# A change to a kernel

A Trainium2 kernel in raw Bass. Each change is traced through the code before it is run; then its result is given, and at the end why.

## The inputs

From the reference program:

~~~python
kernel_name = 'mk_prb_d2_jaxref_r8_5d7f11'
~~~

The reference program's inputs, by name, type and shape:

~~~text
L0_attn_X: float32 [1, 1024, 256]
L0_attn_Wq: float32 [256, 256]
L0_attn_Wk: float32 [256, 256]
L0_attn_Wv: float32 [256, 256]
L0_attn_Wo: float32 [256, 256]
L0_ffn_up_weight: float32 [1024, 256]
L0_ffn_down_weight: float32 [256, 1024]
L0_ffn_up_scale: float32 [1024]
L0_ffn_down_scale: float32 [256]
L0_ffn_output_scale: float32 [1]
L1_attn_wq_sem: float32 [256, 1024]
L1_attn_wk_sem: float32 [256, 1024]
L1_attn_wq_geo: float32 [256, 1024]
L1_attn_wk_geo: float32 [256, 1024]
L1_attn_wv: float32 [256, 2048]
L1_attn_wo: float32 [2048, 256]
L1_attn_gate_logit: float32 [16]
L1_ffn_gate_w: float32 [32, 256]
L1_ffn_gate_up_proj: float32 [32, 192, 256]
L1_ffn_down_proj: float32 [32, 256, 96]
L1_ffn_shared_gate_w: float32 [512, 256]
L1_ffn_shared_up_w: float32 [512, 256]
L1_ffn_shared_down_w: float32 [256, 512]
L1_ffn_shared_expert_gate_w: float32 [1, 256]
~~~

## The kernel

This version passes the check below. Parts that the changes do not touch are left out, as marked.

~~~python
from contextlib import ExitStack
import concourse.bass as bass
from concourse import mybir
F32 = mybir.dt.float32
F32R = mybir.dt.float32r
BF16 = mybir.dt.bfloat16
U32 = mybir.dt.uint32
I32 = mybir.dt.int32
ALU = mybir.AluOpType
ACT = mybir.ActivationFunctionType
AX_X = mybir.AxisListType.X
P = 128
T = 1024
D = 256
KT = D // P
NT = T // P
CH = 512
NC = T // CH
# ... lines 19 to 23 left out
GH = 4
# ... lines 25 to 33 left out
DV = 128
NE = 32
TOPK = 4
# ... lines 37 to 39 left out
HPI = 2
ROUNDS = H1 // HPI
SLOTS = P // 2
# ... lines 43 to 48 left out
MAX_TILES = T // SLOTS
# ... lines 50 to 65 left out
def build(nc, d):
    with ExitStack() as ctx:
# ... lines 68 to 71 left out
        mask_bf = sb("mask_bf", [P, P], BF16)
# ... lines 73 to 75 left out
        bank = ctx.enter_context(nc.psum_tensor("bank", [P, 8, CH], F32))
# ... lines 77 to 115 left out
class Norm:
# ... lines 117 to 130 left out
    def on_vector(self, dve, src, out, before=lambda j: None):
        nc, n = self.nc, 0
        for j in range(NT):
            before(j)
            nc.vector.bn_stats(self.stats[:, j, :], src[:, j, :]).then_inc(self.step, 1)
# ... lines 136 to 139 left out
        nc.vector.tensor_scalar(self.var[:], self.mv[:, :, 1], EPS, None, ALU.add).then_inc(self.step, 1)
# ... lines 141 to 144 left out
        nc.vector.tensor_tensor(self.r1[:], self.r0[:], self.r0[:], ALU.mult).then_inc(self.step, 1)
        dve.wait_ge(self.step, n + 2)
        nc.vector.tensor_tensor(self.r2[:], self.r1[:], self.var[:], ALU.mult).then_inc(self.step, 1)
        dve.wait_ge(self.step, n + 3)
        nc.vector.tensor_scalar(self.r3[:], self.r2[:], -0.5, 1.5, ALU.mult, ALU.add).then_inc(self.step, 1)
        dve.wait_ge(self.step, n + 4)
        nc.vector.tensor_tensor(self.rstd[:], self.r0[:], self.r3[:], ALU.mult).then_inc(self.step, 1)
        dve.wait_ge(self.step, n + 5)
        for j in range(NT):
            nc.vector.tensor_scalar(out[:, j, :], src[:, j, :], self.mv[:, j, 0:1], self.rstd[:, j:j + 1],
                                    ALU.subtract, ALU.mult).then_inc(self.step, 1)
# ... lines 156 to 161 left out
        for which, dst, rows in (("q", q, QK_ROWS), ("k", k, QK_ROWS + 2)):
            sp.dma_start(dst[h * STACK:h * STACK + rows, :].bitcast(F32), rope_scratch[which][2 * pair + h]
                         ).then_inc(loaded, 16)
def project_layer0(nc, d, ctx, sb, bank, x, room, xT_hi, xT_lo, ident, ident_bf, mask_bf, halves, v_all, rope_scratch,
                   q_buf, k_buf, rot_room, early):
    sem = Semaphores(nc, ctx, "a_")
    def buf(name, shape, dt=F32):
        return sb("a_" + name, shape, dt, on=ctx)
# ... lines 170 to 205 left out
    with nc.Block() as block:
# ... lines 207 to 235 left out
        def _(act):
            norm.on_scalar(act)
            act.wait_ge(w_in, 16)
            nc.scalar.copy(w_hi[:], w[:]).then_inc(w_hi_done, 1)
            for c in range(KT):
                for n in range(NC):
                    act.wait_ge(transposed, c * NC + n + 1)
                    nc.scalar.copy(xT_hi[:, c, n * CH:(n + 1) * CH], bank[:, c * NC + n, :]).then_inc(xT_hi_done, 1)
# ... lines 244 to 246 left out
            for m in range(4):
                act.wait_ge(rope_step, STEPS * (m + 1))
                nc.scalar.copy(part_hi[:, m, :], rot[m % 2][:]).then_inc(rot_hi_done, 1)
# ... lines 250 to 264 left out
        def _(dve):
            dve.wait_ge(x_in, 16)
            norm.on_vector(dve, x, xn)
            for c in range(KT):
                for n in range(NC):
                    dve.wait_ge(xT_hi_done, c * NC + n + 1)
                    cols = slice(n * CH, (n + 1) * CH)
                    nc.vector.tensor_tensor(xT_lo[:, c, cols], bank[:, c * NC + n, :],
                                            xT_hi[:, c, cols].bitcast(F32), ALU.subtract).then_inc(xT_lo_done, 1)
            dve.wait_ge(const_in, 48)
            nc.vector.tensor_copy(ident_bf[:], ident[:]).then_inc(consts, 1)
            nc.vector.tensor_copy(mask_bf[:], mask[:]).then_inc(consts, 1)
            nc.vector.tensor_copy(halves[:].rearrange("p a f c -> p (a f) c"), halves_raw).then_inc(consts, 1)
            dve.wait_ge(table_in, 32)
            for m in range(4):
# ... lines 280 to 287 left out
                nc.vector.tensor_tensor(prod[0][:], even, (cos if half == 0 else sin)[:], ALU.mult).then_inc(rope_step, 1)
                nc.vector.tensor_tensor(prod[1][:], odd, (sin if half == 0 else cos)[:], ALU.mult).then_inc(rope_step, 1)
# ... lines 290 to 292 left out
                nc.vector.tensor_tensor(rot[m % 2][:], prod[0][:], prod[1][:],
                                        ALU.subtract if half == 0 else ALU.add).then_inc(rope_step, 1)
            for n in range(NU):
# ... lines 296 to 300 left out
                if n % 2:
                    dve.wait_ge(hid_hi_done, n + 1)
                    nc.vector.tensor_tensor(hid_lo[c][:, u, :], hid[n % NH][:], hid_hi[c][:, u, :].bitcast(F32),
                                            ALU.subtract).then_inc(hid_lo_done[1], 1)
            for n in range(NT):
# ... lines 306 to 310 left out
                nc.vector.tensor_tensor(scaled[n % 2][:], bank[:, 4 + n % 4, 0:D], down_scale[:],
                                        ALU.mult).then_inc(down_scaled, 1)
                dve.wait_ge(down_scaled, n + 1)
                nc.vector.scalar_tensor_tensor(x[:, n, :], scaled[n % 2][:], out_scale[:, 0:1], x[:, n, :],
                                               ALU.mult, ALU.add).then_inc(x_added, 1)
        @block.gpsimd
        def _(pool):
            nc.gpsimd.memset(v_all[:], 1.0).then_inc(v_cleared, 1)
            pool.wait_ge(w_hi_done, 1)
            nc.gpsimd.tensor_tensor(w_lo[:], w[:], w_hi[:].bitcast(F32), ALU.subtract).then_inc(w_lo_done, 1)
            for m in range(4):
                pool.wait_ge(rot_hi_done, m + 1)
                nc.gpsimd.tensor_tensor(part_lo[:, m, :], rot[m % 2][:], part_hi[:, m, :].bitcast(F32),
                                        ALU.subtract).then_inc(rot_lo_done, 1)
            for n in range(0, NU, 2):
                c, u = n // UT, n % UT
                pool.wait_ge(hid_hi_done, n + 1)
                nc.gpsimd.tensor_tensor(hid_lo[c][:, u, :], hid[n % NH][:],
                                        hid_hi[c][:, u, :].bitcast(F32), ALU.subtract).then_inc(hid_lo_done[0], 1)
# ... lines 330 to 385 left out
def attend_layer0(nc, ctx, sb, bank, ident, half_ident, half_mask, v_all, rope_scratch, heads_hi, heads_lo, q_buf, k_buf,
                  room, pair_in, zeros, moe):
    sem = Semaphores(nc, ctx, "b_")
    def buf(name, shape, dt=F32):
        return sb("b_" + name, shape, dt, on=ctx)
    NPR = H0 // 2
    NB = len(q_buf)
# ... lines 393 to 459 left out
    with nc.Block() as block:
        @block.sync
        def _(sp):
            for p in range(NPR):
                sp.wait_ge(maxed, (p + 1) * RING)
                for part, src in enumerate((shift_hi, shift_lo)):
                    for h in range(2):
                        row = h * STACK + QK_ROWS + part
                        dst = q_buf[p % NB][row:row + 1, :].rearrange("o (i q) -> o i q", i=NT)
# ... lines 469 to 479 left out
        def _(pool):
            for g in range(NG):
                for c in range(NC):
                    pool.wait_ge(heads_hi_done, g * NC + c + 1)
                    cols = slice(c * CH, (c + 1) * CH)
                    nc.gpsimd.tensor_tensor(heads_lo[:, g, cols], mean, heads_hi[:, g, cols].bitcast(F32),
                                            ALU.subtract).then_inc(heads_lo_done, 1)
        @block.scalar
        def _(act):
            for name, at in ordered(exp_steps(0.5) + shift_steps(0) + chain_steps("high", 0.4)):
# ... lines 490 to 504 left out
                else:
# ... lines 506 to 508 left out
                    nc.scalar.copy(heads_hi[:, g, c * CH:(c + 1) * CH], mean).then_inc(heads_hi_done, 1)
        @block.vector
        def _(dve):
            for name, at in ordered(max_steps(0.6) + shift_steps(0.1) + chain_steps("take", 0.06)
                                    + chain_steps("invert", 0.14) + chain_steps("divide", 0.22)
                                    + chain_steps("average", 0.3)):
                if name == "max":
# ... lines 516 to 519 left out
                    nc.vector.tensor_reduce(maxes[:, p % 2, c, :, i], bank[:, first:first + 2, 0:w], AX_X, ALU.max,
# ... lines 521 to 525 left out
                elif name == "shift":
                    p = at
                    dve.wait_ge(shift_hi_done, p + 1)
                    nc.vector.tensor_tensor(shift_lo[:, p % 2, :], bank[0:2 * NT, S_BANK + slot_of(p, RING - 1), 0:P],
                                            shift_hi[:, p % 2, :].bitcast(F32), ALU.subtract).then_inc(maxed, 1)
                else:
# ... lines 532 to 540 left out
                    elif name == "divide":
                        dve.wait_ge(inverted, e + 1)
                        nc.vector.tensor_tensor(means, means, inv[:].rearrange("p (b o) -> p b o", o=1)
                                                .to_broadcast([P, CH // SQ, DH0]), ALU.mult).then_inc(divided, 1)
# ... lines 545 to 550 left out
        def _(pe):
# ... lines 552 to 562 left out
            pieces = [(at, "mix", place) for place, at in MIX_PLACE.items()]
            for name, at in ordered(max_steps(0) + shift_steps(-0.2) + exp_steps(0) + pieces):
# ... lines 565 to 583 left out
                elif name == "shift":
# ... lines 585 to 612 left out
                else:
# ... lines 614 to 619 left out
                    for h in range(GH):
                        n, col = PLACE[j, c]
                        src = probs(g * GH + h, n)[:, col:col + end - first]
                        last = nc.tensor.matmul(bank[32 * h:32 * h + 32, O_BANK, first - c * CH:end - c * CH],
                                                v_all[:, j, g * GH + h, :], src, start=(j == 0),
# ... lines 625 to 627 left out
def join_layer0(nc, d, ctx, sb, bank, x, ident, heads_hi, heads_lo, xT_hi, xT_lo, acc, moe, early):
    sem = Semaphores(nc, ctx, "c_")
    def buf(name, shape, dt=F32):
        return sb("c_" + name, shape, dt, on=ctx)
    NR = NE + 2
# ... lines 633 to 647 left out
        sem(n) for n in ("routed", "logitsT_out", "l_transposed", "logits_out"))
    gate_exp, gate_step, gate_transposed, gateT_done = (
        sem(n) for n in ("gate_exp", "gate_step", "gate_transposed", "gateT_done"))
    with nc.Block() as block:
# ... lines 652 to 659 left out
        def _(act):
            act.wait_ge(early["wo_in"], 16)
            nc.scalar.copy(wo_hi[:], wo[:]).then_inc(w_hi_done, 1)
            act.wait_ge(w_in, 16)
            nc.scalar.copy(wr_hi[:], wr[:]).then_inc(w_hi_done, 1)
            norm.on_scalar(act)
            for k in range(KT):
                for c in range(NC):
                    act.wait_ge(x_transposed, k * NC + c + 1)
                    nc.scalar.copy(acc[:, k, c * CH:(c + 1) * CH], bank[:, k * NC + c, :]).then_inc(acc_done, 1)
            for k in range(KT):
                for c in range(NC):
                    act.wait_ge(n_transposed, k * NC + c + 1)
                    nc.scalar.copy(xT_hi[:, k, c * CH:(c + 1) * CH], bank[:, 4 + k * NC + c, :]
                                   ).then_inc(xT_hi_done, 1)
            for c in range(NC):
                act.wait_ge(routed, c + 1)
                nc.scalar.copy(logitsT[:, c * CH:(c + 1) * CH], bank[0:NR, c, :]).then_inc(logitsT_out, 1)
            act.wait_ge(logits_out, 1)
            nc.scalar.activation(ez[:], logits[:, :, NE], ACT.Exp, scale=-1.0).then_inc(gate_exp, 1)
            act.wait_ge(gate_transposed, 1)
            nc.scalar.copy(gateT[:], bank[0:NT, 3, 0:P]).then_inc(gateT_done, 1)
        @block.vector
        def _(dve):
            dve.wait_ge(w_hi_done, 1)
            nc.vector.tensor_tensor(wo_lo[:], wo[:], wo_hi[:].bitcast(F32), ALU.subtract).then_inc(w_lo_done, 1)
            dve.wait_ge(w_hi_done, 2)
            nc.vector.tensor_tensor(wr_lo[:], wr[:], wr_hi[:].bitcast(F32), ALU.subtract).then_inc(w_lo_done, 1)
            def join(j):
                dve.wait_ge(projected, j + 1)
                nc.vector.tensor_tensor(x[:, j, :], bank[:, j, 0:D], x[:, j, :], ALU.add).then_inc(joined, 1)
                dve.wait_ge(joined, j + 1)
            norm.on_vector(dve, x, xn, join)
            for k in range(KT):
                for c in range(NC):
                    dve.wait_ge(xT_hi_done, k * NC + c + 1)
                    cols = slice(c * CH, (c + 1) * CH)
                    nc.vector.tensor_tensor(xT_lo[:, k, cols], bank[:, 4 + k * NC + c, :],
                                            xT_hi[:, k, cols].bitcast(F32), ALU.subtract).then_inc(xT_lo_done, 1)
# ... lines 699 to 702 left out
            nc.vector.tensor_scalar(ez1[:], ez[:], 1.0, None, ALU.add).then_inc(gate_step, 1)
# ... lines 704 to 706 left out
            nc.vector.tensor_scalar(half_gate[:], gate[:], 0.5, None, ALU.mult).then_inc(gate_step, 1)
        @block.tensor
        def _(pe):
# ... lines 710 to 717 left out
            def transpose_all(src, first, done, ready):
                for k in range(KT):
                    for j in range(NT):
                        ready(k, j)
                        last = nc.tensor.transpose(bank[:, first + k * NC + j // TPC, (j % TPC) * P:(j % TPC + 1) * P],
                                                   src[:, j, k * P:(k + 1) * P], ident[:])
# ... lines 724 to 744 left out
def layer1(nc, d, ctx, sb, bank, ident, ident_bf, mask_bf, xT_hi, xT_lo, acc, moe, early):
    sem = Semaphores(nc, ctx, "d_")
    def buf(name, shape, dt=F32):
        return sb("d_" + name, shape, dt, on=ctx)
# ... lines 749 to 792 left out
        sem(n) for n in ("qkw_hi_done", "qkw_lo_done", "gu_hi_done", "gu_lo_done", "ow_hi_done", "ow_lo_done"))
# ... lines 794 to 796 left out
        sem(n) for n in ("rope_step", "rotated", "qk_hi_done", "qk_lo_done"))
    inverted_seen = sem("inverted_seen")
    scored, maxed, exped, inverted, normed = (sem(n) for n in ("scored", "maxed", "exped", "inverted", "normed"))
    transposed, pT_done = sem("transposed"), sem("pT_done")
    head_hi_done = sem("head_hi_done")
# ... lines 802 to 808 stand in the diff
    slot_xT_done, slot_tanh_done, slot_g_done, slot_y_done = (
        sem(n) for n in ("slot_xT_done", "slot_tanh_done", "slot_g_done", "slot_y_done"))
# ... lines 811 to 816 stand in the diff
        for s in shape:
            n *= s
        view = probs[2 + which][:, at[which]:at[which] + n]
# ... lines 820 to 822 left out
    shifted, expd, soft = (small(0, NT, NE) for _ in range(3))
    iota = small(0, NE + 1)
    mx, total, inv, sum4, sum4e, inv4 = (small(0, NT, 1) for _ in range(6))
    top_idf = small(0, NT, 8)
    top = small(1, NT, 8)
    top_id = small(1, NT, 8).bitcast(U32)
    counts = [small(1, 2 * NE) for _ in range(2)]
    starts, steps_of, ended, ended_n = small(1, NE), small(1, MAX_TILES), small(1, NE), small(1, 1)
# ... lines 831 to 847 stand in the diff
        "T0 S2 A0 S3 B0 S4 A1 S5 qk0 T1 S6 B1 T2 A2 qk1 T3 B2 S7 T4 A3 qk2 pv0 qk3 T5 S8 T6 B3 T7 S9 pv1",
        "S2 A0 S3 T0 B0 A1 S4 qk0 T1 B1 S5 S6 A2 T2 qk1 S7 T3 B2 T4 T5 A3 qk2 pv0 B3 T6 S8 T7 qk3 pv1 S9 v0 v1 "
# ... lines 850 to 904 left out
    def spread(found, name, first, count):
        out, todo = [], 0
        for n, step in enumerate(found):
            out.append(step)
            while todo < count * (n + 1) // len(found):
# ... lines 910 to 912 left out
    QK_UNITS, V_UNITS, PV_UNITS, OUT_UNITS = 2 * NC, NT * HPI * DV // CH, NC, KT * NC
# ... lines 914 to 916 left out
    HALF_UNIT = [0, QK0_UNIT + QK_UNITS + OUT_UNITS]
# ... lines 918 to 920 left out
    assert QK_UNITS == OUT_UNITS
    SHARED_BUF = [2, 0, 1, 2]
    class Head:
        def __init__(self, it, base, hh, kind):
# ... lines 925 to 929 left out
            self.qk = it * (HPI * QK_UNITS) + (base * HPI + hh + 1) * QK_UNITS
# ... lines 931 to 940 left out
    before = Before()
    def unit_places(kind, base):
        at = []
        for hh in range(HPI):
# ... lines 945 to 948 left out
            assert len(places) % 2 == 0
# ... lines 950 to 956 left out
    assert LOOP0 % 2 == 0 and all(u % 2 == 0 for u in HALF_UNIT + [QK0_UNIT, V0_UNIT, OUT1_UNIT])
# ... lines 958 to 965 left out
    def unit_bank(place):
        return bank[:, U_BANK + place % 2, :]
    WIDE = (6, 7, 0, 1, 2, 3)
    assert V0_UNIT % len(WIDE) == 0
# ... lines 970 to 983 left out
    with nc.Block() as block:
        @block.sync
        def _(sp):
            sp.dma_start(iota, d["iota"]).then_inc(iota_in, 16)
            sp.wait_ge(early["gate_stored"], 16)
            sp.dma_start(cb[:], moe["gate"].rearrange("(o t) -> o t", o=1).to_broadcast([P, T])).then_inc(cb_in, 16)
# ... lines 990 to 1004 left out
            sp.wait_ge(qkw_lo_done, 1)
            sp.dma_start(qk_raw[:], d["w_qk1"][1]).then_inc(qk_in, 16)
# ... lines 1007 to 1013 stand in the diff
                           for half in range(2)]
                sp.wait_ge(unit_done, used_units)
# ... lines 1016 to 1022 left out
            def body(h):
                for name, n in steps("SP", SP_ORDER, h):
# ... lines 1025 to 1039 left out
                    elif name == "first":
# ... lines 1041 to 1044 left out
                        sp.wait_ge(scattered, 16 * NT * TOPK)
# ... lines 1046 to 1070 left out
        def _(act):
            def part_hi(dst, src, raw_in, raw_n, used_units, done):
# ... lines 1073 to 1075 left out
                nc.scalar.copy(dst, src).then_inc(done, 1)
            def hidden_hi(pair, par, buf_n, c, out_free):
                act.wait_ge(hid_done, pair + 1)
                act.wait_ge(unit_done, out_free)
                nc.scalar.copy(hid_hi[:, buf_n, c * CH:(c + 1) * CH], hid[par][:]).then_inc(hid_hi_done, 1)
            def qk_part_hi(count, n):
                w, c = QK_OF[n]
                act.wait_ge(rotated, count + n + 1)
                nc.scalar.copy(qk_hi[w][:, c * CH:(c + 1) * CH], rot[n % 2][:]).then_inc(qk_hi_done, 1)
# ... lines 1085 to 1092 left out
            act.wait_ge(route_step, SHIFT_STEP)
            nc.scalar.activation(expd, shifted, ACT.Exp).then_inc(route_exp, 1)
            for p in range(SHARED_PAIRS):
# ... lines 1096 to 1110 left out
                    part_hi(vw_hi[:], vw_raw[:], vw_in, 16, None, vw_hi_done)
                for q in ([p - 1] if p % (2 * NC) else []) + ([p] if p % (2 * NC) == 2 * NC - 1 else []):
                    hidden_hi(q, q % 2, q // NC % 2, q % NC, HALF_UNIT[half])
# ... lines 1114 to 1119 stand in the diff
                for name, n in steps("ACT", ACT_ORDER, h):
                    if name == "S":
                        if n >= NP_:
                            act.wait_ge(transposed, h.tu + UNITS_OF[n - NP_][-1] + 1)
                        exp(h, n)
                    elif name == "T":
                        for tu in UNITS_OF[n]:
# ... lines 1127 to 1129 left out
                            nc.scalar.copy(pT[c][:, j:j + blocks, col:col + P],
# ... lines 1131 to 1134 left out
                    elif name == "pv":
                        act.wait_ge(unit_done, unit_of(h, "pv", n) + 1)
                        c = PV_CHUNK[n]
                        nc.scalar.copy(head_hi[h.hh][:, c * CH:(c + 1) * CH], bank_of(h, "pv", n)
# ... lines 1139 to 1146 left out
                    elif name == "A":
                        src = bank_of(h, "A", n)
                        act.wait_ge(unit_done, unit_of(h, "A", n) + 1)
                        nc.scalar.activation(slot_tanh[:, 0:DMOE], src[:, D:D + DMOE], ACT.Tanh, scale=0.5
                                             ).then_inc(slot_tanh_done, 1)
                        nc.scalar.copy(slot_xT[(n + 1) % 2][:], src[:, 0:D].rearrange("p (k s) -> p k s", k=KT)
                                       ).then_inc(slot_xT_done, 1)
                    elif name == "X":
                        act.wait_ge(unit_done, unit_of(h, "X", n) + 1)
                        nc.scalar.copy(slot_xT[0][:, n, :], bank_of(h, "X", n)[:, 0:P]).then_inc(slot_xT_done, 1)
                    elif name == "B":
                        act.wait_ge(unit_done, unit_of(h, "B", n) + 1)
                        act.wait_ge(y_slot_free[(n + 1) % 2], h.tiles(2, n) * 16 + 16)
                        nc.scalar.copy(slot_y[(n + 1) % 2][:], bank_of(h, "B", n)[:, P:P + D]).then_inc(slot_y_done, 1)
                    elif name == "F":
                        act.wait_ge(unit_done, unit_of(h, "F", n) + 1)
                        act.wait_ge(y_slot_free[(TILES - 1) % 2], 16 * (TILES // 2 + 1))
                        nc.scalar.copy(slot_y[(TILES - 1) % 2][:, n * P:(n + 1) * P], bank_of(h, "F", n)[:, 0:P]
# ... lines 1165 to 1167 left out
        def _(dve):
            def pair_steps(pair, par, c, unit, hid_free):
                dve.wait_ge(tanh_done, pair + 1)
                dve.wait_ge(hid_done, pair)
                nc.vector.scalar_tensor_tensor(g_act[:], tanh[par][:], 1.0, wide_bank(unit), ALU.add, ALU.mult
# ... lines 1173 to 1175 left out
                nc.vector.tensor_tensor(g_act[:], g_act[:], wide_bank(unit + 1), ALU.mult).then_inc(unit_free, 1)
                dve.wait_ge(unit_free, unit + 2)
                dve.wait_ge(hid_lo_done, hid_free)
                nc.vector.tensor_tensor(hid[par][:], g_act[:], cb[:, c * CH:(c + 1) * CH], ALU.mult
                                        ).then_inc(hid_done, 1)
            def out_add(unit, n, src):
# ... lines 1182 to 1184 left out
                nc.vector.tensor_tensor(acc[:, k, c * CH:(c + 1) * CH], acc[:, k, c * CH:(c + 1) * CH],
                                        src, ALU.add).then_inc(unit_free, 1)
            def rope(unit, count, n, src, first=False):
                w, c = QK_OF[n]
                cols = slice(c * CH, (c + 1) * CH)
                def product(dst, rows, table):
                    if w == "q":
                        return nc.vector.scalar_tensor_tensor(dst, src[rows, :], gs_now[rows, 0:1], table[rows, cols],
                                                              ALU.mult, ALU.mult)
                    return nc.vector.tensor_tensor(dst, src[rows, :], table[rows, cols], ALU.mult)
                low, high = slice(DS, DS + 32), slice(DS + 32, P)
                dve.wait_ge(unit_done, unit + 1)
                if n >= 1 or not first:
                    dve.wait_ge(rotated, count + n)
                product(swap[low, :], high, sin).then_inc(rope_step, 1)
                product(swap[high, :], low, sin).then_inc(rope_step, 1)
                if n >= 2 or not first:
                    dve.wait_ge(qk_lo_done, count + n - 1)
                product(rot[n % 2][:], slice(0, P), cos).then_inc(unit_free, 1)
                dve.wait_ge(rope_step, (count + n) * 2 + 2)
                dve.wait_ge(unit_free, unit + 1)
                nc.vector.tensor_tensor(rot[n % 2][DS:P, :], rot[n % 2][DS:P, :], swap[DS:P, :], ALU.add
                                        ).then_inc(rotated, 1)
            def v_copy(unit, n, src):
                dve.wait_ge(unit_done, unit + 1)
                nc.vector.tensor_copy(v[:, n * VT:(n + 1) * VT, :, :],
                                      src.rearrange("p (j h e) -> p j h e", j=VT, h=HPI)).then_inc(unit_free, 1)
            def maximum(h, s):
                dve.wait_ge(scored, h.slot + s + 1)
                nc.vector.tensor_reduce(neg_max[:, h.col(s)], score_bank(s, width(s)), AX_X, ALU.max, negate=True
# ... lines 1215 to 1218 left out
            scale = float(DS) ** -0.5
            def gates():
                dve.wait_ge(gate_step, 1)
                nc.vector.tensor_scalar(g1[:], ge[:], 1.0, None, ALU.add).then_inc(gate_step, 1)
# ... lines 1223 to 1225 left out
                nc.vector.tensor_scalar(gs[0:DS, :], ge[0:DS, :], scale, None, ALU.mult)
                nc.vector.tensor_scalar(gs[DS:P, :], ge[DS:P, :], -scale, scale, ALU.mult, ALU.add).then_inc(gate_step, 1)
                dve.wait_ge(gate_step, 4)
                nc.vector.tensor_copy(gs_now[:], gs[:, 0:1]).then_inc(gate_step, 1)
            count = [0]
            def route(ins, wait=True):
                ins.then_inc(route_step, 1)
                count[0] += 1
                if wait:
                    dve.wait_ge(route_step, count[0])
            def route_softmax_shift():
                experts = logits[:, :, 0:NE]
                route(nc.vector.tensor_reduce(mx, experts, AX_X, ALU.max))
                route(nc.vector.tensor_tensor(shifted, experts, mx.to_broadcast([P, NT, NE]), ALU.subtract))
                assert count[0] == SHIFT_STEP
            def route_softmax():
                dve.wait_ge(route_exp, 1)
                route(nc.vector.tensor_reduce(total, expd, AX_X, ALU.add))
                route(nc.vector.reciprocal(inv, total))
                route(nc.vector.tensor_tensor(soft, expd, inv.to_broadcast([P, NT, NE]), ALU.mult))
            def route_top():
                for j in range(NT):
                    route(nc.vector.max(top[:, j, :], soft[:, j, :]), wait=j == NT - 1)
# ... lines 1249 to 1305 stand in the diff
                for q in range(2 * NC):
                    p = a * 2 * NC + q
                    pair_steps(p, p % 2, q % NC, HALF_UNIT[a] + 2 * q, max(0, p - 1))
# ... lines 1309 to 1315 stand in the diff
                    dve.wait_ge(table_in, 32)
# ... lines 1317 to 1322 stand in the diff
                    for n in range(1, V_UNITS):
                        v_copy(V0_UNIT + n, n, unit_bank(n))
# ... lines 1325 to 1329 left out
            def body(h):
                for name, n in steps("DVE", DVE_ORDER, h):
# ... lines 1332 to 1344 left out
                    elif name == "pv":
                        dve.wait_ge(head_hi_done, h.h * PV_UNITS + (n + 1))
                        cols = slice(PV_CHUNK[n] * CH, (PV_CHUNK[n] + 1) * CH)
                        nc.vector.tensor_tensor(head_lo[h.hh][:, cols], bank_of(h, "pv", n),
                                                head_hi[h.hh][:, cols].bitcast(F32), ALU.subtract).then_inc(unit_free, 1)
                    elif name == "out":
                        out_add(unit_of(h, "out", n), n, bank_of(h, "out", n))
                    elif name == "A":
                        src, tile = bank_of(h, "A", n), h.tiles(1, n)
                        dve.wait_ge(slot_tanh_done, tile + 1)
                        dve.wait_ge(slot_xT_done, tile + 3)
                        nc.vector.scalar_tensor_tensor(slot_g[:, 0:DMOE], slot_tanh[:, 0:DMOE], 1.0, src[:, D:D + DMOE],
                                                       ALU.add, ALU.mult).then_inc(slot_g_done, 1)
                        dve.wait_ge(slot_g_done, tile + 1)
                        nc.vector.tensor_tensor(slot_h[:, 0:DMOE], slot_g[:, 0:DMOE], src[:, D + DMOE:D + GU2], ALU.mult
# ... lines 1360 to 1372 left out
                    elif name == "G":
# ... lines 1374 to 1376 left out
                        if k == 0:
                            nc.vector.tensor_scalar(moe_sum[:, j, :], gathered[:, n % NG_, :], weight, None, ALU.mult
                                                    ).then_inc(summed, 1)
                        else:
                            dve.wait_ge(summed, n - NT + 1)
                            nc.vector.scalar_tensor_tensor(moe_sum[:, j, :], gathered[:, n % NG_, :], weight,
                                                           moe_sum[:, j, :], ALU.mult, ALU.add).then_inc(summed, 1)
            rounds(dve, body)
        @block.gpsimd
        def _(pool):
            def part_lo(dst, src, hi, hi_done, n, done):
                pool.wait_ge(hi_done, n)
                nc.gpsimd.tensor_tensor(dst, src, hi.bitcast(F32), ALU.subtract).then_inc(done, 1)
            def hidden_lo(pair, par, buf_n, c):
                pool.wait_ge(hid_hi_done, pair + 1)
                cols = slice(c * CH, (c + 1) * CH)
                nc.gpsimd.tensor_tensor(hid_lo[:, buf_n, cols], hid[par][:], hid_hi[:, buf_n, cols].bitcast(F32),
                                        ALU.subtract).then_inc(hid_lo_done, 1)
            def qk_part_lo(count, n):
                w, c = QK_OF[n]
                cols = slice(c * CH, (c + 1) * CH)
                pool.wait_ge(qk_hi_done, count + n + 1)
                nc.gpsimd.tensor_tensor(qk_lo[w][:, cols], rot[n % 2][:], qk_hi[w][:, cols].bitcast(F32),
                                        ALU.subtract).then_inc(qk_lo_done, 1)
            def normalise(h, s):
                pool.wait_ge(inverted, h.slot + s + 1)
                pool.sem_inc(inverted_seen)
                nc.gpsimd.tensor_scalar(probs[s % NP_][:, 0:width(s)], probs[s % NP_][:, 0:width(s)],
                                        row_inv[:, h.col(s)], 1.0, ALU.mult, ALU.mult).then_inc(normed, 1)
            def gu_part_lo(n):
                part_lo(gu_lo[SHARED_BUF[n]][:], gu_raw[:], gu_hi[SHARED_BUF[n]][:], gu_hi_done, n + 1, gu_lo_done)
# ... lines 1408 to 1417 stand in the diff
                    pool.wait_ge(y_slot_free[0], 16 * (TILES // 2 + 1))
                    pool.wait_ge(y_slot_free[1], 16 * (TILES // 2 + 2))
                if n >= NG_:
                    pool.wait_ge(summed, n - NG_ + 1)
# ... lines 1422 to 1427 stand in the diff
                nc.gpsimd.memset(slot_y[n][:], 0.0).then_inc(y_slot_free[n], 16)
            gu_part_lo(0)
            for p in range(SHARED_PAIRS):
# ... lines 1431 to 1434 left out
                    part_lo(qkw_lo[:], qk_raw[:], qkw_hi[:], qkw_hi_done, 1, qkw_lo_done)
                elif c == 1 and t % 2 == 1:
# ... lines 1437 to 1447 stand in the diff
            for n in range(8, PREFACE_SCATTERS):
                scatter(n)
# ... lines 1450 to 1453 left out
            def body(h):
                for name, n in steps("POOL", POOL_ORDER, h):
                    if name == "S":
                        normalise(h, n)
                    elif name == "qk":
                        qk_part_lo(h.qk, n)
# ... lines 1460 to 1471 left out
        def _(pe):
# ... lines 1473 to 1515 left out
            def scores(s):
                i = TILE[s % NT]
                for col, w in score_chunks(i):
# ... lines 1519 to 1523 left out
                                                stop=(n == 2 and not diagonal))
                    if diagonal:
# ... lines 1526 to 1532 stand in the diff
                    last = nc.tensor.matmul(counts_of[:, j + 1:NT + 1, :], ones_bf[:],
                                            chosen[:, j:j + 1, :].to_broadcast([P, NT - j, NE]), start=False,
                                            stop=(j == NT - 1))
                last.then_inc(counted, 1)
            for a in range(2):
# ... lines 1538 to 1543 left out
                if a == 0:
                    pe.wait_ge(qkw_lo_done, 1)
                    for n in range(QK_UNITS):
                        qk_unit(QK0_UNIT + 2 * n, n, wide_bank(QK0_UNIT + 2 * n), len(WIDE))
# ... lines 1548 to 1554 stand in the diff
                    pe.wait_ge(qk_lo_done, 3)
                    pe.wait_ge(unit_free, V0_UNIT)
                    scores(NT)
# ... lines 1558 to 1565 left out
            def body(h):
                for name, n in steps("PE", PE_ORDER, h):
# ... lines 1568 to 1601 left out
                    elif name == "out":
                        if n == 0:
                            pe.wait_ge(ow_lo_done, h.round + (ST // 2 + 1))
                            if h.kind == "last":
                                pe.wait_ge(summed, NT * TOPK)
                        out_unit(unit_of(h, "out", n), n, bank_of(h, "out", n),
                                 [(b, head_hi[b][:], head_lo[b][:]) for b in range(HPI)], h.kind == "last")
                    elif name == "A":
# ... lines 1610 to 1617 left out
                        for k in range(KT):
                            for half in range(2):
                                rows = slice(half * SLOTS, (half + 1) * SLOTS)
# ... lines 1621 to 1624 left out
                    elif name == "B":
# ... lines 1626 to 1629 left out
                        for half in range(2):
                            rows = slice(half * SLOTS, (half + 1) * SLOTS)
# ... lines 1632 to 1639 left out
                    elif name == "F":
                        pe.wait_ge(unit_free, unit_of(h, "F", n) - 1)
                        for half in range(2):
                            rows = slice(half * SLOTS, (half + 1) * SLOTS)
# ... lines 1644 to 1648 left out
def _constants(np):
# ... lines 1650 to 1662 left out
    return {
# ... lines 1664 to 1666 left out
        "iota": np.concatenate([np.tile(np.arange(NE, dtype=f32), (P, 1)), np.arange(P, dtype=f32)[:, None]], axis=1),
        "zeros": np.zeros((P, D), f32),
    }
def _layout(np, a):
# ... lines 1671 to 1699 left out
    gu = a["L1_ffn_gate_up_proj"].reshape(NE, GU2, KT, P).transpose(0, 3, 2, 1).reshape(NE, P, KT * GU2)
    dn = np.zeros((NE, P, D), np.float32)
# ... lines 1702 to 1726 left out
~~~

## The check

Each version is built for the chip and then run in the instruction-level simulator with its race detector on. The run must end, and the outputs must be finite and agree with the reference within bounds. A version can fail by a data race, a semaphore race, a deadlock, NaN or inf, wrong values, a read of memory that it has not written, or a refusal by the build. The simulator fills memory that was never written with NaN and refuses most reads of bytes that still belong to an earlier tile. The race detector takes semaphore waits and drains, with what follows from them, as order. Queue order serves between TensorE's matmuls and transposes, except in the row-tile case below; on another engine it does not order a compute instruction's write after an earlier compute instruction's read, whatever the distance. It also counts as data races, when nothing orders them, two engines on one PSUM bank and 32-partition quadrant, reads included; two matmuls from different row tiles of one tiling mode into one bank and quadrant; and two Pool instructions in which different Q7 cores both read or both write the same 16 partitions, the cores being counted from each operand's start partition. A wait on an engine's compute instruction covers its earlier compute instructions. Most reads of SBUF or PSUM bytes last written under another tensor's name are refused, padding included.

## Change 1, to the kernel above

~~~diff
--- before.py
+++ after.py
@@ -802,7 +802,8 @@
     tanh_done, hid_done, hid_hi_done, hid_lo_done = (
         sem(n) for n in ("tanh_done", "hid_done", "hid_hi_done", "hid_lo_done"))
     out_done = sem("out_done")
-    iota_in, route_step, route_exp, counted = (sem(n) for n in ("iota_in", "route_step", "route_exp", "counted"))
+    iota_in, route_step, route_exp, counted, place_step, counts_out = (
+        sem(n) for n in ("iota_in", "route_step", "route_exp", "counted", "place_step", "counts_out"))
     scattered, expert_stored, cleared = sem("scattered"), sem("expert_stored"), sem("cleared")
     weights_in = [sem(f"weights_in{n}") for n in range(RW)]
     slots_in = [sem(f"slots_in{n}") for n in range(2)]
@@ -811,6 +812,7 @@
     y_slot_free = [sem(f"y_slot_free{n}") for n in range(2)]
     gathered_in = [sem(f"gathered_in{n}") for n in range(NG_)]
     summed = sem("summed")
+    ones_made = sem("ones_made")
     at = [0, 0]
     def small(which, *shape):
         n = 1
@@ -831,17 +833,21 @@
     spot = small(1, TOPK, NT)
     pT0 = pT[0][:].rearrange("p j t -> p (j t)")
     hits = pT0[:, 0:TOPK * NT * NE].rearrange("p (k j e) -> p k j e", k=TOPK, j=NT)
-    place = pT0[:, 1024:1024 + NT * NE].rearrange("p (j e) -> p j e", j=NT)
+    spots = pT0[:, 1024:1024 + NT * NE].rearrange("p (j e) -> p j e", j=NT)
     more = pT0[:, 1280:1280 + NE * MAX_TILES].rearrange("p (e m) -> p e m", e=NE)
+    pair_hits = pT0[:, 1024:1024 + 2 * NT * NE].rearrange("p (k j e) -> p k j e", k=2, j=NT)
     top_w = buf("top_w", [P, NT, TOPK])
     x_row, y_row = buf("x_row", [P, TOPK, NT], U32), buf("y_row", [P, TOPK, NT], U32)
     expert_of = buf("expert_of", [P, 1], I32)
+    counts_sb = buf("counts_sb", [P, NT, NE])
     chosen = buf("chosen", [P, NT + 1, NE], BF16)
     before_bf, ones_bf = buf("before_bf", [P, P], BF16), buf("ones_bf", [P, P], BF16)
     S_BANK, T_BANK, U_BANK = 0, 4, 6
     SHIFT_STEP = 2
-    CHOOSE_STEPS = SHIFT_STEP + 3 + 2 * NT + 5 + TOPK + 4
-    PLACE_STEPS = CHOOSE_STEPS + 20
+    HIT_STEPS = SHIFT_STEP + 3 + 2 * NT + 1 + TOPK + 1
+    TILE_STEPS = HIT_STEPS + 4 + 2
+    ROW_STEPS = TILE_STEPS + 6
+    CHOOSE_STEPS, PLACE_STEPS = 2, 2 + 10
     counts_of = bank[:, T_BANK, 0:(NT + 1) * NE].rearrange("p (j e) -> p j e", e=NE)
     NEXT = ("qk", "v")
     PE_ORDER = [
@@ -1007,7 +1013,7 @@
             sp.wait_ge(vw_hi_done, 1)
             sp.wait_ge(vw_lo_done, 1)
             sp.dma_start(vw_raw[:], d["w_v1"][1]).then_inc(vw_in, 16)
-            sp.wait_ge(route_step, PLACE_STEPS)
+            sp.wait_ge(route_step, ROW_STEPS)
             sp.dma_start(moe["expert"], expert_of[0:2 * BLOCKS, :]).then_inc(expert_stored, 16)
             def load_weights(slot, tile, used_units):
                 experts = [sp.value_load(moe["expert"][bass.ds(tile * 2 + half, 1), :], min_val=0, max_val=NE - 1)
@@ -1114,6 +1120,9 @@
                 if p == 2 * NC - 1:
                     for n in range(QK_UNITS):
                         qk_part_hi(0, n)
+                        if n == 0:
+                            act.wait_ge(counted, 1)
+                            nc.scalar.copy(counts_sb[:], counts_of[:, 0:NT, :]).then_inc(counts_out, 1)
             exp(before, NT)
             exp(before, NT + 1)
             def body(h):
@@ -1249,57 +1258,39 @@
                 for j in range(NT):
                     route(nc.vector.max_index(top_id[:, j, :], top[:, j, :], soft[:, j, :]), wait=j == NT - 1)
             def route_weights():
-                dve.wait_ge(iota_in, 16)
-                route(nc.vector.tensor_copy(top_idf, top_id), wait=False)
                 route(nc.vector.tensor_reduce(sum4, top[:, :, 0:TOPK], AX_X, ALU.add))
                 route(nc.vector.tensor_scalar(sum4e, sum4, 1e-20, None, ALU.add))
                 route(nc.vector.reciprocal(inv4, sum4e))
                 route(nc.vector.scalar_tensor_tensor(top_w[:], top[:, :, 0:TOPK], 0.5,
                                                      inv4.to_broadcast([P, NT, TOPK]), ALU.mult, ALU.mult))
-            def route_choose():
+            def route_hits():
+                dve.wait_ge(iota_in, 16)
+                route(nc.vector.tensor_copy(top_idf, top_id))
                 for k in range(TOPK):
                     route(nc.vector.tensor_tensor(
                         hits[:, k, :, :], iota[:, 0:NE].rearrange("p (o e) -> p o e", o=1).to_broadcast([P, NT, NE]),
                         top_idf[:, :, k:k + 1].to_broadcast([P, NT, NE]), ALU.is_equal), wait=False)
-                route(nc.vector.tensor_scalar(before_bf[:], mask_bf[:], 0.0, None, ALU.is_lt), wait=False)
-                route(nc.vector.memset(ones_bf[:], 1.0), wait=False)
-                route(nc.vector.memset(chosen[:, NT, :], 0.0))
-                with nc.allow_low_precision("counts of 0 to 4 are exact"):
-                    route(nc.vector.tensor_reduce(chosen[:, 0:NT, :], hits.rearrange("p k j e -> p j e k"), AX_X, ALU.add))
-                assert count[0] == CHOOSE_STEPS
-            def route_place():
+                route(nc.vector.tensor_scalar(steps_of, iota[:, 0:MAX_TILES], float(SLOTS), None, ALU.mult))
+                assert count[0] == HIT_STEPS
+            def route_tiles():
                 dve.wait_ge(counted, 1)
                 totals = counts_of[:, NT, :]
-                for n in range(2):
-                    route(nc.vector.memset(counts[n], 0.0), wait=False)
-                route(nc.vector.tensor_scalar(steps_of, iota[:, 0:MAX_TILES], float(SLOTS), None, ALU.mult))
                 route(nc.vector.tensor_tensor(
                     more, totals.rearrange("p (e o) -> p e o", o=1).to_broadcast([P, NE, MAX_TILES]),
                     steps_of.rearrange("p (o m) -> p o m", o=1).to_broadcast([P, NE, MAX_TILES]), ALU.is_gt))
                 route(nc.vector.tensor_reduce(starts, more, AX_X, ALU.add))
-                src = starts
-                for n in range(5):
-                    dst, shift = counts[n % 2], 1 << n
-                    if n == 0:
-                        route(nc.vector.tensor_copy(counts[1][:, NE:2 * NE], starts))
-                    a = counts[(n + 1) % 2]
-                    route(nc.vector.tensor_tensor(dst[:, NE:2 * NE], a[:, NE:2 * NE], a[:, NE - shift:2 * NE - shift],
-                                                  ALU.add))
-                ends = counts[0][:, NE:2 * NE]
-                route(nc.vector.tensor_scalar(ended, ends, iota[:, NE:NE + 1], None, ALU.is_le), wait=False)
-                route(nc.vector.tensor_tensor(starts, ends, starts, ALU.subtract))
-                route(nc.vector.scalar_tensor_tensor(
-                    place, starts.rearrange("p (o e) -> p o e", o=1).to_broadcast([P, NT, NE]), float(SLOTS),
-                    counts_of[:, 0:NT, :], ALU.mult, ALU.add))
-                route(nc.vector.tensor_tensor(hits, hits, place.rearrange("p (o j) e -> p o j e", o=1)
-                                              .to_broadcast([P, TOPK, NT, NE]), ALU.mult))
+                assert count[0] == TILE_STEPS
+            def route_rows():
+                dve.wait_ge(place_step, PLACE_STEPS)
+                route(nc.vector.tensor_scalar(ended, counts[0][:, NE:2 * NE], iota[:, NE:NE + 1], None, ALU.is_le),
+                      wait=False)
                 route(nc.vector.tensor_reduce(spot, hits, AX_X, ALU.add))
                 route(nc.vector.tensor_copy(x_row[:], spot), wait=False)
                 route(nc.vector.tensor_scalar(y_row[:], spot, float(P), None, ALU.add), wait=False)
                 route(nc.vector.tensor_reduce(ended_n, ended, AX_X, ALU.add))
                 route(nc.vector.tensor_scalar(expert_of[:], ended_n, float(NE - 1), None, ALU.min))
-                assert count[0] == PLACE_STEPS, count[0]
-            between = [route_softmax, route_top, route_weights, route_choose]
+                assert count[0] == ROW_STEPS, count[0]
+            between = [route_softmax, route_top, route_hits, route_weights]
             route_softmax_shift()
             dve.wait_ge(cb_in, 16)
             for a in range(2):
@@ -1309,7 +1300,7 @@
                     if between:
                         between.pop(0)()
                     elif q == 0:
-                        route_place()
+                        route_rows()
                 if a == 0:
                     gates()
                     dve.wait_ge(gate_step, 5)
@@ -1317,6 +1308,8 @@
                     for n in range(QK_UNITS):
                         rope(QK0_UNIT + 2 * n, 0, n, wide_bank(QK0_UNIT + 2 * n), first=True)
                         out_add(QK0_UNIT + 2 * n + 1, n, wide_bank(QK0_UNIT + 2 * n + 1))
+                        if n == 1:
+                            route_tiles()
                 else:
                     v_copy(V0_UNIT, 0, unit_bank(0))
                     maximum(before, NT)
@@ -1408,10 +1401,38 @@
             def scatter(n):
                 k, j = n // NT, n % NT
                 if n == 0:
-                    pool.wait_ge(route_step, PLACE_STEPS)
+                    pool.wait_ge(route_step, ROW_STEPS)
                     pool.wait_ge(moe["zeroed"], 16 * H0 // 2)
                 nc.gpsimd.indirect_dma_start(moe["x"], bass.IndirectOffsetOnAxis(ap=x_row[:, k, j:j + 1], axis=0),
                                              moe["xn"][:, j, :], None).then_inc(scattered, 16)
+            count = [0]
+            def place(ins):
+                ins.then_inc(place_step, 1)
+                count[0] += 1
+                pool.wait_ge(place_step, count[0])
+            def choose():
+                pool.wait_ge(route_step, HIT_STEPS)
+                place(nc.gpsimd.tensor_tensor(pair_hits, hits[:, 0:2, :, :], hits[:, 2:4, :, :], ALU.add))
+                place(nc.gpsimd.tensor_tensor(chosen[:, 0:NT, :], pair_hits[:, 0, :, :], pair_hits[:, 1, :, :], ALU.add))
+                assert count[0] == CHOOSE_STEPS
+            def place_hits():
+                pool.wait_ge(route_step, TILE_STEPS)
+                pool.wait_ge(ones_made, 5)
+                for n in range(5):
+                    dst, shift = counts[n % 2], 1 << n
+                    if n == 0:
+                        place(nc.gpsimd.tensor_scalar(counts[1][:, NE:2 * NE], starts, 1.0, None, ALU.mult))
+                    a = counts[(n + 1) % 2]
+                    place(nc.gpsimd.tensor_tensor(dst[:, NE:2 * NE], a[:, NE:2 * NE], a[:, NE - shift:2 * NE - shift],
+                                                  ALU.add))
+                place(nc.gpsimd.tensor_tensor(starts, counts[0][:, NE:2 * NE], starts, ALU.subtract))
+                place(nc.gpsimd.tensor_scalar(starts, starts, float(SLOTS), None, ALU.mult))
+                pool.wait_ge(counts_out, 1)
+                place(nc.gpsimd.tensor_tensor(
+                    spots, starts.rearrange("p (o e) -> p o e", o=1).to_broadcast([P, NT, NE]), counts_sb[:], ALU.add))
+                place(nc.gpsimd.tensor_tensor(hits, hits, spots.rearrange("p (o j) e -> p o j e", o=1)
+                                              .to_broadcast([P, TOPK, NT, NE]), ALU.mult))
+                assert count[0] == PLACE_STEPS, count[0]
             def gather(n):
                 k, j = n // NT, n % NT
                 if n == 0:
@@ -1422,6 +1443,11 @@
                 nc.gpsimd.indirect_dma_start(gathered[:, n % NG_, :], None, moe["y"],
                                              bass.IndirectOffsetOnAxis(ap=y_row[:, k, j:j + 1], axis=0)
                                              ).then_inc(gathered_in[n % NG_], 16)
+            nc.gpsimd.tensor_scalar(before_bf[:], mask_bf[:], 0.0, None, ALU.is_lt).then_inc(ones_made, 1)
+            nc.gpsimd.memset(ones_bf[:], 1.0).then_inc(ones_made, 1)
+            nc.gpsimd.memset(chosen[:, NT, :], 0.0).then_inc(ones_made, 1)
+            for n in range(2):
+                nc.gpsimd.memset(counts[n], 0.0).then_inc(ones_made, 1)
             nc.gpsimd.memset(slot_h[:], 0.0).then_inc(cleared, 1)
             nc.gpsimd.memset(slot_hT[:], 0.0).then_inc(cleared, 1)
             for n in range(2):
@@ -1437,11 +1463,18 @@
                     part_lo(ow_lo[:], ow_raw[:], ow_hi[:], ow_hi_done, t // 2 + 1, ow_lo_done)
                 elif c == 1:
                     part_lo(vw_lo[:], vw_raw[:], vw_hi[:], vw_hi_done, 1, vw_lo_done)
-                for q in ([p - 1] if p % (2 * NC) else []) + ([p] if p % (2 * NC) == 2 * NC - 1 else []):
-                    hidden_lo(q, q % 2, q // NC % 2, q % NC)
+                if p % (2 * NC):
+                    hidden_lo(p - 1, (p - 1) % 2, (p - 1) // NC % 2, (p - 1) % NC)
                 if p == 2 * NC - 1:
-                    for n in range(QK_UNITS):
-                        qk_part_lo(0, n)
+                    choose()
+                if p % (2 * NC) == 2 * NC - 1:
+                    hidden_lo(p, p % 2, p // NC % 2, p % NC)
+                if p == 2 * NC - 1:
+                    qk_part_lo(0, 0)
+                    qk_part_lo(0, 1)
+                    place_hits()
+                    qk_part_lo(0, 2)
+                    qk_part_lo(0, 3)
                 if p in (SHARED_PAIRS - 2, SHARED_PAIRS - 1):
                     for n in range(4):
                         scatter((p - (SHARED_PAIRS - 2)) * 4 + n)
@@ -1526,7 +1559,8 @@
                         last = nc.tensor.matmul(out[:, w - P:w], ident_bf[:], mask_bf[:], start=False, stop=True)
                 last.then_inc(scored, 1)
             def count_choices():
-                pe.wait_ge(route_step, CHOOSE_STEPS)
+                pe.wait_ge(ones_made, 3)
+                pe.wait_ge(place_step, CHOOSE_STEPS)
                 nc.tensor.matmul(counts_of.rearrange("p j e -> p (j e)"), before_bf[:],
                                  chosen[:].rearrange("p j e -> p (j e)"), start=True, stop=False)
                 for j in range(NT):
@@ -1548,7 +1582,8 @@
                         pe.wait_ge(hid_lo_done, 2 * NC)
                         pe.wait_ge(ow_lo_done, 1)
                         out_unit(QK0_UNIT + 2 * n + 1, n, wide_bank(QK0_UNIT + 2 * n + 1), output, ring=len(WIDE))
-                    count_choices()
+                        if n == 0:
+                            count_choices()
                 else:
                     pe.wait_ge(vw_lo_done, 1)
                     v_unit(V0_UNIT, 0, unit_bank(0))
~~~

### Trace

1. The hunks in order.
 - New semaphores `place_step`, `counts_out`, `ones_made`.
 - `place` becomes `spots`. `pair_hits` is a view of `pT[0]`, columns 1024 to 1535. New SBUF buffer `counts_sb` [P, 8, 32] F32. New step constants.
 - SP: the wait before the expert store becomes `ROW_STEPS`.
 - ACT: after `qk_part_hi(0, 0)` it waits for `counted` and copies `counts_of[:, 0:NT, :]` (bank 4) to `counts_sb`.
 - DVE: `route_choose` and `route_place` become `route_hits`, `route_tiles`, `route_rows`. `route_tiles` stands after unit n == 1 of the rope loop, `route_rows` after pair 4.
 - Pool: the scatter wait, `choose`, `place_hits`, five set-up instructions, and their places in the shared loop.
 - PE: `count_choices` waits for `ones_made` and `place_step`, and moves to after n == 0.

2. Do the step counts agree? With NT = 8 and TOPK = 4, SHIFT is 2, softmax adds 3, max and max_index add 16, `top_idf` 1, hits 4 and `steps_of` 1. That is 27, equal to `HIT_STEPS` = 2+3+16+1+4+1. `route_weights` adds 4 and `route_tiles` 2, giving 33 = `TILE_STEPS`. `route_rows` adds ended, spot, x_row, y_row, ended_n and expert_of, giving 39 = `ROW_STEPS`. Pool `choose` makes 2; `place_hits` makes 1+5 scan steps, 1 subtract, 1 scale, 1 spots and 1 hits, 10 in all, giving 12. All asserts hold.

3. Are the new views within bounds and safe in time? `hits` fills `pT0` columns 0 to 1023. `pair_hits` fills 1024 to 1535, overlapping `spots` (1024 to 1279) and `more` (1280 to 1791). `choose` writes and reads `pair_hits` with a wait after each step. DVE writes `more` after `counted`, which PE raises after `place_step` 2, so the overlap is ordered. Pool writes `spots` after `TILE_STEPS`, when `more` has been reduced. This closes.

4. Are operands initialised? `before_bf`, `ones_bf`, `chosen[:, NT, :]` and both `counts` are written by the five `ones_made` instructions; `mask_bf` was written in layer 0's block. PE waits for 3, which covers the first three of them, and `place_hits` waits for 5. `chosen[:, 0:NT, :]` comes from the second `choose` step, which `place_step` 2 covers. Values: two exact adds of the hit flags equal the former reduction, and the scan of `starts` has the same shifts 1, 2, 4, 8, 16 as before; the last, n = 4, writes `counts[0]`.

5. Pool operands: the Trainium skill's PSUM page bars GpSimd from PSUM. `place_hits` reads `counts_sb` in SBUF instead, so it is legal. The GPSIMD page warns that consecutive Pool instructions do not order the cores; each `place` waits on its own count, so dependent steps are ordered. All of these operands run over the full 128 partitions.

6. Can the new waits deadlock? Pool at p = 3 runs `hidden_lo(2)`, then `choose`, which needs `route_step` 27, reached by DVE after q = 2. DVE pair 3 needs `hid_lo_done` max(0, 2) = 2, met by pairs 0 and 1. Then Pool does `hidden_lo(3)`, PE passes `hid_lo_done` 4 for output unit 0 and counts. PE's count waits are already reachable. ACT does `qk_part_hi(0, 0)` after `rotated` 1, then waits for `counted`. DVE ropes 0 and 1 need `rotated` 1 but no `qk_lo_done`, since n < 2 with `first=True`. Rope 2 needs `qk_lo_done` 1, supplied by Pool's `qk_part_lo(0, 0)`; rope 3 needs 2, supplied before `place_hits`. `place_hits` then needs 33, which `route_tiles` gave after n = 1. No cycle appears.

7. What reads bank 4 once it is counted? On ACT: `nc.scalar.copy(counts_sb[:], counts_of[:, 0:NT, :])`, columns 0 to 255 of bank 4, all partitions. On DVE in `route_tiles`: `totals = counts_of[:, NT, :]`, columns 256 to 287 of the same bank, all partitions. Two engines thus touch one bank in all four quadrants. The columns are disjoint, but the PSUM page says any two of the engines on one bank and quadrant collide, reads against reads and disjoint columns included. Does anything order the two?

8. From ACT to DVE: the copy increments `counts_out`, whose only wait is Pool's, in `place_hits`, after `TILE_STEPS`. The next ACT increment that would carry the copy is `qk_hi_done` 2 from `qk_part_hi(0, 1)`. Pool turns that into `qk_lo_done` 2, and DVE first waits for 2 in rope n = 3, after `route_tiles`. Rope n = 1 waits for `unit_done`, `rotated` 1, `rope_step` and its own `unit_free`. `out_add` 1 needs the PE unit; its left-out lines and PE's unit helpers cannot be read, but nothing printed makes PE wait for the ACT copy.

9. From DVE to ACT: before its copy ACT has waited for `rotated` 1 and `counted` 1. `counted` precedes `route_tiles`' read, and `rotated` 1 is from rope 0. Neither covers the `more` instruction, whose increment is `route_step` 32. So the two accesses share only the predecessor `counted` and run free after it. Before the change DVE alone read `counts_of`, so the pair is new.

10. Later order: `route_rows` waits for `place_step` 12, which follows `counts_out`, so later DVE work is ordered after the copy. That comes too late for `route_tiles`. The x_row scatters wait for 39 and the SP store likewise, so those close.

11. Weighing: counts, initialisation, Pool legality and progress all hold. The remaining fault is the unordered pair in bank 4, ACT's copy against DVE's `is_gt` read of totals, present on every schedule as a missing order. The check counts this as a data race. The forecast is a PSUM bank conflict, with a small chance that an unprinted helper wait orders the two.

Verdict before the run: it fails with a data race (chance of passing: 8 in 100).

### Result

The version failed with a data race.

~~~text
PsumBankConflict: PSUM bank conflict (core 0): DVE READ(bank) and the earlier Activation READ(bank) both use PSUM bank 4, partitions 0-31, and nothing orders them: the earlier instruction is Activation instruction #224 and engine DVE is only synchronized with Activation instructions through #222.
Prior Instruction I-3972 : ACT TensorCopy wait:S[d_counted]>=1 out=[dt.float32@d_counts_sb_set:[[256, 128], [1, 256]]] in=[dt.float32@bank_set+2048:[[4096, 128], [1, 256]]]  update:S[d_counts_out]++1
Current Instruction I-4754 : DVE TensorTensor wait:S[d_counted]>=1 out=[dt.float32@d_pT0_set+1280:[[2048, 128], [1, 512]]] in=[dt.float32@bank_set+2304:[[4096, 128], [1, 32], [0, 16]], dt.float32@d_probs3_set+288:[[1024, 128], [0, 32], [1, 16]]] op=AluOpType.is_gt  update:S[d_route_step]++1
~~~

## Trying a fix

Steps 7 to 9 found it: I-3972, instruction #224, is ACT's copy at bank+2048; I-4754 is `route_tiles`' `is_gt` at bank+2304. Both wait only for `counted`; DVE knows ACT through #222. DVE must wait for `counts_out`, which also implies `counted`.

~~~diff
--- before.py
+++ after.py
@@ -1274,5 +1274,5 @@
                 assert count[0] == HIT_STEPS
             def route_tiles():
-                dve.wait_ge(counted, 1)
+                dve.wait_ge(counts_out, 1)
                 totals = counts_of[:, NT, :]
                 route(nc.vector.tensor_tensor(
~~~

The copy's completion now precedes DVE's read of bank 4, and PE's counts precede both through ACT. ACT reaches the copy on `rotated` 1 and `counted` 1, neither of which needs `route_tiles`, so no printed cycle appears. Pool's wait for `route_step` 33 still orders later bank users behind both reads. Pool's new steps could hide a second fault in left-out lines, but the printed orders close, so a pass is likely. Chance of passing: 87 in 100.

The patched version passed the check.

The pass confirms that `counts_out` was the order DVE lacked; the patched version was not run on a chip. It cures the fault and keeps the whole change, at the price that DVE's `is_gt` now always comes after ACT's copy. ACT's copy could likely wait for `TILE_STEPS` on `route_step` instead, which was not tried. The forecast's claim on later bank users rests partly on left-out lines, such as PE's transposes.

## Why change 1 failed

The rule that decides is the check's own: two engines on one PSUM bank and quadrant need an order between them, reads included. In the passing kernel DVE alone read `counts_of`, in `route_place`, so no such pair of reads existed; PE's matmuls were ordered before that read by `counted`.

A chip could be harmed: the Trainium skill's PSUM page measured a ScalarE read with a VectorE read on one bank and quadrant, disjoint columns included, as `PSUM_COLLISION` with mostly wrong data. That needs the reads to overlap in time; whether these two would was not tried on a chip.

The trace in hindsight. The forecast was right: steps 7 to 9 decided the case, and they hold. One statement is false, in step 6: "DVE ropes 0 and 1 need `rotated` 1". Rope 0 skips that wait, since `if n >= 1 or not first` fails, and itself produces `rotated` 1; only rope 1 waits for it. The conclusion on progress is unaffected. Step 8 rested partly on left-out lines of `out_add` and the PE helpers; the failing run settles that doubt. The patched version keeps the step counts and the placement of `choose` and `place_hits`, so its pass bears out steps 2 and 6's conclusion in the simulator, with one wait of DVE now tied to ACT's copy.

To carry over. When a change gives a second engine an access to a PSUM bank and 32-partition quadrant that another engine already accesses, look for an order between the two accesses, by a wait, a drain or a chain of them, even where both only read and their columns are disjoint; a shared wait on the producer does not by itself order them.
